# A change to a kernel

A Trainium2 kernel in raw Bass. Each change is traced through the code before it is run; then its result is given, and at the end why.

## The inputs

The reference program's inputs, by name, type and shape:

~~~text
L0_attn_q: float32 [1, 2048, 128]
L0_attn_W_query: float32 [16, 128, 8]
L0_attn_W_key: float32 [16, 128, 8]
L0_attn_W_val: float32 [16, 128, 8]
L0_attn_W_out: float32 [16, 8, 128]
L0_ffn_slot_init: float32 [64, 128]
L0_ffn_slot_scale: float32 [64, 1]
L0_ffn_w1: float32 [64, 256]
L0_ffn_b1: float32 [64]
L0_ffn_w2: float32 [64, 64]
L0_ffn_b2: float32 [64]
L0_ffn_gru_wih: float32 [384, 128]
L0_ffn_gru_whh: float32 [384, 128]
L0_ffn_gru_bih: float32 [384]
L0_ffn_gru_bhh: float32 [384]
L0_ffn_wv: float32 [128, 128]
L0_ffn_bv: float32 [128]
L0_ffn_wo: float32 [128, 128]
L0_ffn_bo: float32 [128]
L0_ffn_tau: float32 [1]
L0_c: float32 [1, 128]
L0_wmod: float32 [128, 768]
L1_attn_Wq: float32 [128, 128]
L1_attn_Wk: float32 [128, 128]
L1_attn_Wv: float32 [128, 128]
L1_attn_Wb: float32 [128]
L1_attn_ln_g: float32 [128]
L1_attn_ln_b: float32 [128]
L1_ffn_gate_w: float32 [64, 128]
L1_ffn_gate_b: float32 [64]
L1_ffn_expert_w: float32 [64, 128, 128]
L1_ffn_expert_b: float32 [64, 128]
L1_c: float32 [1, 128]
L1_wmod: float32 [128, 768]
L2_attn_Wr: float32 [128, 128]
L2_attn_Wk: float32 [128, 128]
L2_attn_Wv: float32 [128, 128]
L2_attn_Wo: float32 [128, 128]
L2_attn_W1: float32 [512, 128]
L2_attn_b1: float32 [512]
L2_attn_W2: float32 [128, 512]
L2_attn_b2: float32 [128]
L2_attn_ln1_g: float32 [128]
L2_attn_ln1_b: float32 [128]
L2_attn_ln2_g: float32 [128]
L2_attn_ln2_b: float32 [128]
L2_ffn_CB: float32 [128, 128]
L2_ffn_SCB: float32 [128]
L2_ffn_bias: float32 [128]
L2_c: float32 [1, 128]
L2_wmod: float32 [128, 768]
L3_attn_wq: float32 [128, 128]
L3_attn_wk: float32 [128, 128]
L3_attn_wv: float32 [128, 128]
L3_attn_wgq: float32 [128, 64]
L3_attn_wgk: float32 [128, 64]
L3_attn_wgv: float32 [128, 64]
L3_attn_r_out_w: float32 [64, 128]
L3_attn_gate_local_w: float32 [16, 8]
L3_attn_gate_remote_w: float32 [16, 8]
L3_attn_w_out: float32 [128, 128]
L3_ffn_centroids: float32 [8, 128]
L3_ffn_ln_g: float32 [128]
L3_ffn_ln_b: float32 [128]
L3_ffn_w1: float32 [8, 128, 512]
L3_ffn_b1: float32 [8, 512]
L3_ffn_w2: float32 [8, 512, 128]
L3_ffn_b2: float32 [8, 128]
L3_c: float32 [1, 128]
L3_wmod: float32 [128, 768]
~~~

## The kernel

This version passes the check below. Parts that the changes do not touch are left out, as marked.

~~~python
from contextlib import ExitStack
from itertools import accumulate
import numpy as np
import concourse.bass as bass
from concourse import mybir
F32 = mybir.dt.float32
BF16 = mybir.dt.bfloat16
I32 = mybir.dt.int32
U32 = mybir.dt.uint32
ALU = mybir.AluOpType
ACT = mybir.ActivationFunctionType
AX_X = mybir.AxisListType.X
P = 128
S = 2048
NT = S // P
BANK = 512
NC4 = S // BANK
LN_EPS = 1e-5
SHIFT_A, SCALE_A, GATE_A, SHIFT_B, SCALE_B, GATE_B = range(6)
class Chain:
    def __init__(self, eng, sem):
        self.eng, self.sem, self.n = eng, sem, 0
# ... lines 23 to 27 left out
    def __call__(self, ins):
        self.mark(ins)
        self.wait()
class Stage:
    def __init__(self, nc, name):
        self.nc, self.name, self.ctx = nc, name, ExitStack()
# ... lines 34 to 38 left out
    def sb(self, name, shape, dt=F32):
        return self.ctx.enter_context(self.nc.sbuf_tensor(f"{self.name}_{name}", shape, dt))
    def ps(self, name, shape, dt=F32):
        return self.ctx.enter_context(self.nc.psum_tensor(f"{self.name}_{name}", shape, dt))
    def sem(self, name):
        return self.nc.alloc_semaphore(f"{self.name}_{name}")
# ... lines 45 to 56 left out
def bcast(ap, *shape):
    return ap.broadcast_to(list(shape))
def c4(j):
    return slice(j * BANK, (j + 1) * BANK)
def c1(t):
    return slice(t * P, (t + 1) * P)
# ... lines 63 to 69 left out
        ones = st.sb("ones", [P, P])
        ps = st.ps("ps", [P, 7, BANK])
# ... lines 72 to 83 left out
            def _(sp):
                sp.dma_start(c_cols[:], d["c_cols"]).then_inc(c_loaded, 16)
                for l in range(4):
                    sp.dma_start(wmod[:, l, :], d["wmod"][:, l, :]).then_inc(wmod_loaded[l], 16)
            @block.scalar
            def _(act):
                act.dma_start(g.x[:], d["x"].rearrange("(t p) f -> p t f", p=P)).then_inc(x_loaded, 16)
                act.dma_start(g.ident[:], d["ident"]).then_inc(x_loaded, 16)
                act.wait_ge(c_loaded, 16)
                act.activation(sig[:], c_cols[:], ACT.Sigmoid).then_inc(sig_done, 1)
                act.wait_ge(x_loaded, 32)
# ... lines 95 to 130 left out
    def __init__(self, st, layer):
        self.layer = layer
        self.floor = st.sb("gate_floor", [P, 2, P])
        self.sign = st.sb("gate_sign", [P, 2, P])
        self.step = st.sem("rows_finish")
    def __call__(self, pool, g):
        link = Chain(pool, self.step)
# ... lines 138 to 145 left out
def stage_norm(nc, g, name, src, normed, turned=None, scale_col=None, shift_col=None, beside=None):
# ... lines 147 to 153 left out
        ps = st.ps("ps", [P, 4, BANK])
# ... lines 155 to 161 left out
            def _(pool):
                if beside is not None:
                    beside(pool, g)
# ... lines 165 to 184 left out
            def _(pe):
                for t in range(NT if turned is not None else 0):
                    pe.wait_ge(tile_normed, t + 1)
                    mm = pe.transpose(ps[:, t // 4, c1(t % 4)], normed[:, t, :], g.ident[:])
                    if t % 4 == 3:
                        mm.then_inc(bank_full, 1)
            @block.scalar
            def _(act):
                act.wait_ge(var_ready, 1)
                act.activation(std[:], var[:], ACT.Sqrt).then_inc(std_ready, 1)
                for j in range(NC4 if turned is not None else 0):
                    act.wait_ge(bank_full, j + 1)
                    act.activation(turned[:, c4(j)], ps[:, j, :], ACT.Identity, bias=shift_col, scale=scale_col)
# ... lines 198 to 201 left out
def adaln(nc, g, layer, scale, shift, also=None):
    with Stage(nc, f"rows{layer}{scale}") as st:
# ... lines 204 to 210 left out
        stage_norm(nc, g, f"ada{layer}{scale}", g.x, g.xn, g.hT, mod_col(g, layer, scale), mod_col(g, layer, shift),
                   beside)
L0_H, L0_K = 16, 8
GROUP = 4
# ... lines 215 to 221 stand in the diff
MASK_BIG = -1e30
LOWEST = float(np.finfo(np.float32).min)
# ... lines 224 to 226 left out
def rest_parts(link, eng, parts, rest, full, done):
# ... lines 228 to 240 stand in the diff
        k = st.sb("k", [P, S])
        rest = st.sb("rest", [P, S])
        pool_rest = st.sb("pool_rest", [P, POOL_COLS.stop - POOL_COLS.start])
        ps = st.ps("ps", [P, 8, BANK])
# ... lines 245 to 247 left out
        v_filled = st.sem("v_filled")
# ... lines 249 to 264 stand in the diff
                        sp.wait_ge(pool_parts_done, 1)
                    for i in range(3):
                        sp.dma_start(dram[i], parts[i][:]).then_inc(stored, 16)
# ... lines 268 to 281 left out
            def _(act):
# ... lines 283 to 288 left out
                for j in range(NC4):
                    act.wait_ge(v_done, j + 1)
                    for t in range(4):
                        act.activation(V_aug[:, 4 * j + t, :, 0:L0_K],
                                       ps[:, j, c1(t)].rearrange("p (h k) -> p h k", h=L0_H), ACT.Identity)
# ... lines 294 to 300 stand in the diff
                    dve.wait_ge(parts_done, n + 1)
            @block.gpsimd
            def _(pool):
                pool.memset(V_aug[:, :, :, L0_K + 1:], 0.0).then_inc(v_filled, 1)
                pool.memset(V_aug[:, :, :, L0_K:L0_K + 1], 1.0).then_inc(v_filled, 1)
                pool.wait_ge(chunk_read, 2 * NC4)
                rest_parts(Chain(pool, pool_chain), pool, [p[:, POOL_COLS] for p in kp], pool_rest[:], k[:, POOL_COLS],
# ... lines 308 to 314 stand in the diff
        half_negmax = st.sb("half_negmax", [P, 2, NT, 2])
        negmax = st.sb("negmax", [P, NT])
        rest = st.sb("rest", [P, NT])
        nm = st.sb("nm", [P, 2, 3, NT], BF16)
        nm_rows = st.sb("nm_rows", [3 * NT, 2, P], BF16)
        pv_sb = st.sb("pv_sb", [P, 2, BANK])
        rden = st.sb("rden", [P, 4, NC4])
        ident16 = loads["ident16"]
        ps_m = st.ps("ps_m", [P, 2, 2 * BANK])
        ps_sv = st.ps("ps_sv", [P, 4, BANK])
        ps_s = ps_sv[:, 0:3, :]
        ps_v = ps_sv[:, 3, :]
# ... lines 327 to 330 left out
        loaded = [st.sem(f"loaded{b}") for b in range(HEAD_BUFS)]
        scored = [st.sem("scored_low"), st.sem("scored_high")]
        expd = st.sem("expd")
        pv_done = st.sem("pv_done")
        pv_copied = st.sem("pv_copied")
        m_filled = st.sem("m_filled")
        m_read = st.sem("m_read")
        nm_ready = st.sem("nm_ready")
        nm_placed = [st.sem("nm_placed0"), st.sem("nm_placed1")]
# ... lines 340 to 344 left out
        turns, place = [], {}
        negate_before = {}
        copy_before = {}
        plan = {}
# ... lines 349 to 376 left out
        with st.block() as block:
# ... lines 378 to 401 left out
            def _(pe):
# ... lines 403 to 430 left out
                def values(h, kt, part):
# ... lines 432 to 434 left out
                    for c in range(NC4):
                        if part == 0:
                            pe.wait_ge(expd, (h * NT + kt) * NC4 + c + 1)
# ... lines 438 to 444 left out
                for n in range(2 * NT):
                    t, half = n // 2, n % 2
                    if n >= 4:
                        pe.wait_ge(first_read, n - 3)
                    for i in range(2):
                        at = slice(HALF_ROWS * i, HALF_ROWS * i + TERMS)
                        pe.matmul(first_scores[n % 4][:, i * BANK:(i + 1) * BANK], Q[at, 0, c1(t)],
                                  K[at, 0, c4(2 * half + i)], start=True, stop=True).then_inc(first_filled, 1)
                pe.wait_ge(first_read, 2 * NT)
# ... lines 454 to 459 stand in the diff
                        todo = list(plan[h, kt])
                        for pair in range(2):
                            n = (h * NT + kt) * NC4 + 2 * pair
                            if n >= 2:
                                pe.wait_ge(expd, n - 1)
                            for i in range(2):
                                at = slice(HALF_ROWS * i, HALF_ROWS * i + WITH_MAX)
                                pe.matmul(ps_s[:, (n + i) % 3, :], K[at, h % HEAD_BUFS, c1(kt)],
                                          Q[at, h % HEAD_BUFS, c4(2 * pair + i)], start=True,
                                          stop=True).then_inc(scored[i], 1)
# ... lines 470 to 497 left out
                def copy_values(h):
                    dve.wait_ge(pv_done, NT * (h + 1))
                    if h >= 2:
                        dve.wait_ge(m_filled, filled_by[place["pv", h - 2]])
                    dve.tensor_copy(pv_sb[:, h % 2, :], ps_v).then_inc(pv_copied, 1)
# ... lines 503 to 529 left out
def stage_project_out(nc, loads, w_name, g, name, O, gate_row):
    with Stage(nc, name) as st:
        w = loads[w_name]
        OT = st.sb("OT", [P, S])
        ps_t = st.ps("ps_t", [P, 4, BANK])
# ... lines 535 to 539 left out
        with st.block() as block:
# ... lines 541 to 554 left out
            def _(act):
                for j in range(NC4):
                    act.wait_ge(turned, j + 1)
                    act.activation(OT[:, c4(j)], ps_t[:, j, :], ACT.Identity).then_inc(copied, 1)
# ... lines 559 to 566 left out
def layer0_attention(nc, d, g):
    with Stage(nc, "l0") as st:
        for_parts = Loads(nc, d, st, "parts", "l0_wqkv")
# ... lines 570 to 586 stand in the diff
    with Stage(nc, "l0route") as st:
# ... lines 588 to 603 left out
        ps_m = st.ps("ps_m", [P, BANK])
# ... lines 605 to 654 left out
            def _(pool):
                pool.memset(alphaT[SLOTS:SLOTS + 1, :], 1.0).then_inc(ones_row, 1)
                pool.wait_ge(ones_row, 1)
# ... lines 658 to 701 left out
        ones = st.sb("ones", [P, SLOTS])
# ... lines 703 to 715 left out
        ps_t = st.ps("ps_t", [P, BANK])
# ... lines 717 to 736 left out
            def _(sp):
                sp.wait_ge(loads.done, loads.all)
                sp.dma_start(out_w[SLOTS:SLOTS + 1, :], loads["l0_bo"][:]).then_inc(bo_placed, 16)
# ... lines 740 to 776 left out
            def _(act):
                act.wait_ge(gates_done, 1)
                act.activation(rz[:], ps_g[:, 0:256], ACT.Sigmoid).then_inc(rz_ready, 1)
                act.wait_ge(n_in, 1)
                act.activation(n[:], hn[:], ACT.Tanh).then_inc(n_ready, 1)
# ... lines 782 to 915 left out
        ps_t = st.ps("ps_t", [P, 2, BANK])
# ... lines 917 to 927 left out
        m_done = st.sem("m_done")
# ... lines 929 to 1060 left out
        ps_v = st.ps("ps_v", [P, 2, BANK])
        ps_s = st.ps("ps_s", [P, BANK])
# ... lines 1063 to 1088 left out
            def _(act):
                for c in range(NT):
                    act.wait_ge(o_done, c + 1)
                    act.activation(O[:, c, :], ps_o[:, c % 2, 0:P], ACT.Identity).then_inc(o_copied, 1)
# ... lines 1093 to 1116 left out
            def _(pool):
                pool.wait_ge(rows_ready, 1)
                pool.tensor_tensor(g.x[:], g.x[:], bcast(shift[:].unsqueeze(1), P, NT, P), ALU.add)\
                    .then_inc(shifted, 1)
                pool.wait_ge(shifted, 1)
# ... lines 1122 to 1138 left out
        O = st.sb("O", [P, NT, P])
# ... lines 1140 to 1158 left out
        ones = st.sb("ones", [P, P], BF16)
        ones_row = st.sb("ones_row", [P, EXPERTS])
        not_yet = loads["not_yet"]
# ... lines 1162 to 1169 left out
        place = st.sb("place", [P, EXPERTS, NT])
# ... lines 1171 to 1261 left out
        ps_t = st.ps("ps_t", [P, 2, BANK])
# ... lines 1263 to 1363 left out
def layer1_experts(nc, d, g):
    sorted_in = nc.dram_tensor("l1_sorted_in", [GANGS * GANG, P], F32, kind="Internal").ap()
    sorted_out = nc.dram_tensor("l1_sorted_out", [GANGS * GANG, P], F32, kind="Internal").ap()
    with Stage(nc, "l1ffn") as st:
        W = st.sb("W", [P, EXPERTS, P])
        zeros = st.sb("zeros", [P, P])
# ... lines 1370 to 1418 left out
    link = Chain(dve, m.step)
    link.mark(dve.memset(m.shifted[:], 0.0))
    link(dve.memset(m.count[:], 0.0))
    for _ in range(passes - 1):
# ... lines 1423 to 1429 left out
        link = Chain(dve, m.step)
# ... lines 1431 to 1444 left out
def stage_l2_mix(nc, loads, g, h_tm, r):
    with Stage(nc, "l2mix") as st:
        w = loads["l2_wrkvo"]
        X = st.sb("X", [P, 3, S])
# ... lines 1449 to 1453 left out
        ps = st.ps("ps", [P, 8, BANK])
# ... lines 1455 to 1476 left out
            def _(act):
                for n in range(3 * NC4):
                    act.wait_ge(in_done, n + 1)
                    act.activation(tokens_of(X_steps, LENGTH, n // NC4, n % NC4), by_chunk(ps[:, n % 8, :], LENGTH),
                                   ACT.Identity, scale=0.5).then_inc(in_copied, 1)
# ... lines 1482 to 1523 left out
        ps = st.ps("ps", [P, 8, BANK])
# ... lines 1525 to 1568 left out
        ps = st.ps("ps", [P, 4, BANK])
        ps_t = st.ps("ps_t", [P, 4, BANK])
# ... lines 1571 to 1592 left out
            def _(act):
                act.wait_ge(bias_ready, 1)
                act.wait_ge(h2_done, 1)
                for j in range(NC4):
                    act.activation(tokens_of(in_steps, OUT_LENGTH, 0, j), by_chunk(ps[:, j, :], OUT_LENGTH),
                                   ACT.Identity, scale=0.5, bias=half_b[:]).then_inc(h2_copied, 1)
# ... lines 1599 to 1619 left out
def layer2_spiking(nc, d, g):
    with Stage(nc, "l2") as st:
# ... lines 1622 to 1633 left out
        X = st.sb("X", [P, 4, S])
# ... lines 1635 to 1640 left out
        loads = Loads(nc, d, st, "product", "l2_CBT", "l2_SCB", "l2_bias")
# ... lines 1642 to 1646 left out
        ps = st.ps("ps", [P, 4, BANK])
# ... lines 1648 to 1653 left out
            def _(pe):
                pe.wait_ge(loads.done, loads.all)
                for t in range(NT):
                    mm = pe.matmul(ps[:, t // 4, c1(t % 4)], g.hT[:, c1(t)], w[:], start=True, stop=True)
                    if t % 4 == 3:
                        mm.then_inc(done, 1)
            @block.gpsimd
            def _(pool):
                pool.wait_ge(rows_ready, 1)
                pool.tensor_tensor(g.x[:], g.x[:], bcast(bias[:].unsqueeze(1), P, NT, P), ALU.add).then_inc(shifted, 1)
                pool.wait_ge(shifted, 1)
# ... lines 1665 to 1681 left out
WINDOW = 32
# ... lines 1683 to 1693 stand in the diff
# ... lines 1694 to 1699 left out
        ident16 = loads["ident16"]
# ... lines 1701 to 1706 left out
        probs = st.sb("probs", [P, PROBS, LAT_H, LATENTS])
        top = st.sb("top", [P, 2, LAT_H])
        den = st.sb("den", [P, 2, LAT_H])
        rden = st.sb("rden", [P, 2, LAT_H])
        PT = st.sb("PT", [P, 2, BANK])
        ps_a = st.ps("ps_a", [P, 4, BANK])
        ps_t = st.ps("ps_t", [P, 2, BANK])
# ... lines 1714 to 1724 left out
        scored = st.sem("scored")
        sub_ready = st.sem("sub_ready")
        expd = st.sem("expd")
# ... lines 1728 to 1734 left out
        with st.block() as block:
            @block.sync
            def _(sp):
                sp.wait_ge(stored, 16 * 6)
                for grp in range(2):
                    load_group(sp, Q, K, q_parts, k_parts, grp, group_loaded)
# ... lines 1741 to 1832 left out
            def _(dve):
# ... lines 1834 to 1845 left out
                for t in range(NT + 3):
                    if t < NT:
                        b = t % 2
                        dve.wait_ge(scored, t + 1)
                        s3 = ps_a[:, t % 4, :].rearrange("p (h n) -> p h n", h=LAT_H)
                        link(dve.tensor_reduce(top[:, b, :], s3, AX_X, ALU.max))
                        if t >= 2:
                            dve.wait_ge(expd, t - 1)
                        dve.tensor_tensor(sc[:, b], s3, bcast(top[:, b, :].unsqueeze(2), P, LAT_H, LATENTS),
                                          ALU.subtract).then_inc(sub_ready, 1)
                    if 1 <= t <= NT:
                        b, pb = (t - 1) % 2, (t - 1) % PROBS
                        dve.wait_ge(expd, t)
                        link(dve.tensor_reduce(den[:, b, :], probs[:, pb], AX_X, ALU.add))
                        if t >= 3:
                            dve.wait_ge(p_ready, t - 2)
                        dve.reciprocal(rden[:, b, :], den[:, b, :]).then_inc(rden_ready, 1)
# ... lines 1863 to 1878 stand in the diff
        nm_rows = st.sb("nm_rows", [3 * NT, GROUP, P], BF16)
# ... lines 1880 to 2072 stand in the diff
        remote_scaled = st.sem("remote_scaled")
        local_scaled = st.sem("local_scaled")
        heads = lambda ap: ap.rearrange("p t (h k) -> p (t h) k", k=L3_K)
        gate = lambda i: bcast(gates[:, i, :, :].rearrange("p t h -> p (t h)").unsqueeze(2), P, NT * L3_H, L3_K)
        with st.block() as block:
            @block.gpsimd
            def _(pool):
                pool.tensor_tensor(heads(gated[:]), heads(rem[:]), gate(1), ALU.mult)\
                    .then_inc(remote_scaled, 1)
                pool.wait_ge(remote_scaled, 1)
            @block.vector
            def _(dve):
                dve.tensor_tensor(heads(O[:]), heads(O[:]), gate(0), ALU.mult).then_inc(local_scaled, 1)
                dve.wait_ge(local_scaled, 1)
                dve.wait_ge(remote_scaled, 1)
                dve.tensor_tensor(O[:], O[:], gated[:], ALU.add)
def layer3_attention(nc, d, g):
    q_parts = nc.dram_tensor("l3_q_parts", [3, P, S], BF16, kind="Internal").ap()
    k_parts = nc.dram_tensor("l3_k_parts", [3, P, S], BF16, kind="Internal").ap()
# ... lines 2092 to 2116 stand in the diff
CAP = S // E3
# ... lines 2118 to 2120 left out
def stage_l3_select(nc, loads, nT, slot):
    with Stage(nc, "l3sel") as st:
        cent = loads["l3_centT"]
        multiples = loads["multiples"]
        before = loads["before"]
        not_yet = loads["not_yet"]
        ones = st.sb("ones", [P, P], BF16)
# ... lines 2128 to 2134 left out
        key = st.sb("key", [P, NT])
# ... lines 2136 to 2152 left out
        ps_s = st.ps("ps_s", [P, BANK])
        ps_c = st.ps("ps_c", [P, 2, BANK])
        ones_ready = st.sem("ones_ready")
        scored = st.sem("scored")
# ... lines 2157 to 2260 left out
        ones = st.sb("ones", [1, P])
# ... lines 2262 to 2266 left out
        ps_t = st.ps("ps_t", [P, 2, BANK])
# ... lines 2268 to 2386 left out
            def _(dve):
                affine(dve, dve_step, slice(0, SPLIT))
            @block.gpsimd
            def _(pool):
                affine(pool, pool_step, slice(SPLIT, NT))
def layer3_experts(nc, d, g):
    sorted_in = nc.dram_tensor("sorted_in", [S, P], F32, kind="Internal").ap()
    sorted_out = nc.dram_tensor("sorted_out", [S, P], F32, kind="Internal").ap()
# ... lines 2395 to 2410 left out
def program(nc, d, out, stages=None):
    with ExitStack() as ctx:
        g = Persistent()
        def sb(name, shape, dt=F32):
            return ctx.enter_context(nc.sbuf_tensor(name, shape, dt))
# ... lines 2416 to 2419 left out
        g.hT = sb("hT", [P, S])
        g.mod_rows = sb("mod_rows", [P, 4, 6, P])
        g.mod_cols = sb("mod_cols", [P, 24])
        g.ident = sb("ident_sb", [P, P])
        g.out = out
        stage_setup(nc, d, g)
        for layer_part in (stages or ALL_STAGES):
            with nc.cleanup_on_exit():
# ... lines 2428 to 2435 stand in the diff
    a = {k: np.asarray(v) for k, v in inp.items()}
    heads = lambda w: w.transpose(1, 0, 2).reshape(P, P)
    d = {
        "x": a["L0_attn_q"][0],
        "c_cols": np.concatenate([a[f"L{l}_c"] for l in range(4)], 0).T,
# ... lines 2441 to 2447 stand in the diff
    w1T = a["L0_ffn_w1"].T
    d.update({
        "l0_b1": a["L0_ffn_b1"][:, None], "l0_w1T": np.stack([w1T[:P], w1T[P:]], 1),
# ... lines 2451 to 2471 left out
    d.update({
# ... lines 2473 to 2476 left out
        "l2_ln1cols": np.stack([a["L2_attn_ln1_g"], a["L2_attn_ln1_b"]], 1),
        "l2_ln2g": rows(a["L2_attn_ln2_g"]), "l2_ln2b": rows(a["L2_attn_ln2_b"]),
# ... lines 2479 to 2487 stand in the diff
        "l3_wg": np.stack([a[f"L3_attn_wg{n}"] for n in "qkv"], 1),
        "l3_r_out": a["L3_attn_r_out_w"], "l3_wout": a["L3_attn_w_out"],
# ... lines 2490 to 2497 stand in the diff
        "l3_w2": a["L3_ffn_w2"].reshape(E3, 4, P, P).transpose(2, 0, 1, 3),
        "l3_b1": a["L3_ffn_b1"].reshape(E3, 4, P).transpose(2, 0, 1), "l3_b2": a["L3_ffn_b2"][None],
        "before": bits16(i < j),
# ... lines 2501 to 2518 left out
~~~

## The check

Each version is built for the chip and then run in the instruction-level simulator with its race detector on. The run must end, and the outputs must be finite and agree with the reference within bounds. A version can fail by a data race, a semaphore race, a deadlock, NaN or inf, wrong values, a read of memory that it has not written, or a refusal by the build. The simulator fills memory that was never written with NaN and refuses most reads of bytes that still belong to an earlier tile.

## Change 1, to the kernel above

~~~diff
--- before.py
+++ after.py
@@ -215,7 +215,6 @@
 SPLITS_Q = (0, 0, 1, 0, 1, 2)
 SPLITS_K = (0, 1, 0, 2, 1, 0)
 HEAD_BUFS = 3
-MAX_ROW = 64
 HALF_ROWS = 64
 TERMS = 6 * L0_K
 WITH_MAX = TERMS + 3
@@ -228,13 +227,7 @@
     link(eng.tensor_tensor(rest, full, parts[0], ALU.subtract))
     link(eng.tensor_copy(parts[1], rest))
     eng.tensor_tensor(parts[2], rest, parts[1], ALU.subtract).then_inc(done, 1)
-class ClearOperand:
-    def __init__(self, st, operand):
-        self.operand, self.cleared = operand, st.sem("operand_cleared")
-    def __call__(self, pool, g):
-        pool.memset(self.operand[:].bitcast(F32), 0.0).then_inc(self.cleared, 1)
-        pool.wait_ge(self.cleared, 1)
-def stage_project_parts(nc, loads, w_name, g, name, V_aug, q, qp, kp, K, ones_rows, ones_at, drams=(), stored=None):
+def stage_project_parts(nc, loads, w_name, g, name, V_aug, q, qp, kp, drams=(), stored=None):
     POOL_COLS = slice(1280, S)
     with Stage(nc, name) as st:
         w = loads[w_name]
@@ -249,16 +242,10 @@
         pool_parts_done = st.sem("pool_parts_done")
         pool_chain = st.sem("pool_chain")
         parts_done = st.sem("parts_done")
-        cleared = st.sem("cleared")
-        ones_placed = st.sem("ones_placed")
         chain = st.sem("chain")
         with st.block() as block:
             @block.sync
             def _(sp):
-                sp.wait_ge(cleared, 1)
-                for row in ones_at:
-                    sp.dma_start(K[row:row + 3], ones_rows).then_inc(ones_placed, 16)
-                sp.wait_ge(ones_placed, 16 * len(ones_at))
                 for n, (parts, dram) in enumerate(zip((qp, kp), drams)):
                     sp.wait_ge(parts_done, n + 1)
                     if n == 1:
@@ -294,7 +281,6 @@
             @block.vector
             def _(dve):
                 link = Chain(dve, chain)
-                dve.memset(K[:].bitcast(F32), 0.0).then_inc(cleared, 1)
                 for n, (parts, full, cols) in enumerate(((qp, q, slice(0, S)), (kp, k, slice(0, POOL_COLS.start)))):
                     dve.wait_ge(chunk_read, NC4 * (n + 1))
                     rest_parts(link, dve, [p[:, cols] for p in parts], rest[:, cols], full[:, cols], parts_done)
@@ -308,7 +294,7 @@
                            pool_parts_done)
                 pool.wait_ge(pool_parts_done, 1)
                 pool.wait_ge(v_filled, 2)
-def stage_l0_attend(nc, loads, g, V_aug, qp, kp, Q, K, O):
+def stage_l0_attend(nc, loads, g, V_aug, qp, kp, Q, K, ones_placed, O):
     LEAD = 4
     with Stage(nc, "l0att") as st:
         probs = st.sb("probs", [P, 2, NC4, BANK])
@@ -454,6 +440,7 @@
                 for kt in range(LEAD):
                     for what in plan[-1, kt]:
                         run(what)
+                pe.wait_ge(ones_placed, 2 * 16)
                 for h in range(L0_H):
                     pe.wait_ge(nm_placed[h % 2], 2 * 16 * (h // 2 + 1))
                     for kt in range(NT):
@@ -570,17 +557,20 @@
         for_attend = Loads(nc, d, st, "attend", "ident16")
         for_out = Loads(nc, d, st, "out", "l0_wout")
         Q = st.sb("Q", [P, HEAD_BUFS, S], BF16)
+        K = st.sb("K", [P, HEAD_BUFS, S], BF16)
+        ones_placed = st.sem("ones_placed")
+        for half in range(2):
+            at = HALF_ROWS * half + TERMS
+            nc.sync.dma_start(K[at:at + 3], d["ones_l0"]).then_inc(ones_placed, 16)
         adaln(nc, g, 0, SCALE_A, SHIFT_A)
         O = st.sb("O", [P, NT, P])
         V_aug = st.sb("V_aug", [P, NT, L0_H, 32])
-        K = st.sb("K", [P, HEAD_BUFS, S], BF16)
         qp = [st.sb(f"qp{i}", [P, S], BF16) for i in range(3)]
         kp = [st.sb(f"kp{i}", [P, S], BF16) for i in range(3)]
         with Stage(nc, "l0q") as st_q:
             q = st_q.sb("q", [P, S])
-            stage_project_parts(nc, for_parts, "l0_wqkv", g, "l0proj", V_aug, q, qp, kp, K,
-                                d["ones_l0"], (TERMS, HALF_ROWS + TERMS))
-        stage_l0_attend(nc, for_attend, g, V_aug, qp, kp, Q, K, O)
+            stage_project_parts(nc, for_parts, "l0_wqkv", g, "l0proj", V_aug, q, qp, kp)
+        stage_l0_attend(nc, for_attend, g, V_aug, qp, kp, Q, K, ones_placed, O)
         stage_project_out(nc, for_out, "l0_wout", g, "l0out", O, mod_row(g, 0, GATE_A))
 SLOTS, TOPK, HID = 64, 8, 64
 def stage_l0_route(nc, loads, g, alpha, alphaT, w):
@@ -1683,11 +1673,26 @@
 SPAN = P + WINDOW
 L3_H, L3_K = 16, 8
 LAT_H, LAT_K, LATENTS = 8, 8, 64
+GROUP_BUFS = 3
+BLOCKS = 8
+MASK_ROWS = 2 * WINDOW + BLOCKS
+L3_TERMS = MASK_ROWS + 6 * L3_K
+L3_WITH_MAX = L3_TERMS + 3
 def load_group(sp, Q, K, q_parts, k_parts, grp, loaded):
     for r in range(6):
         for operand, dram, part, at in ((Q, q_parts, SPLITS_Q[r], 0), (K, k_parts, SPLITS_K[r], WINDOW)):
             src = dram[part, GROUP * L3_K * grp:GROUP * L3_K * (grp + 1), :].rearrange("(h k) t -> k h t", k=L3_K)
-            sp.dma_start(operand[L3_K * r:L3_K * (r + 1), grp % 2, :, at:at + S], src).then_inc(loaded[grp % 2], 16)
+            row = MASK_ROWS + L3_K * r
+            sp.dma_start(operand[grp % GROUP_BUFS][row:row + L3_K, :, at:at + S], src)\
+              .then_inc(loaded[grp % GROUP_BUFS], 16)
+CONSTANT_ROWS = 16 * 5
+def load_constant_rows(sp, d, Q, K, buf, placed):
+    for operand, name in ((Q, "local_mask_q"), (K, "local_mask_k")):
+        sp.dma_start(operand[buf][0:MASK_ROWS], bcast(d[name].unsqueeze(1), MASK_ROWS, GROUP, S + WINDOW))\
+          .then_inc(placed, 16)
+    sp.dma_start(K[buf][L3_TERMS:L3_WITH_MAX], d["ones_l3"]).then_inc(placed, 16)
+    sp.dma_start(K[buf][MASK_ROWS:L3_TERMS, :, 0:WINDOW], d["zeros_l3"][0:L3_TERMS - MASK_ROWS]).then_inc(placed, 16)
+    sp.dma_start(Q[buf][MASK_ROWS:L3_WITH_MAX, :, S:S + WINDOW], d["zeros_l3"]).then_inc(placed, 16)
 def stage_l3_latent(nc, loads, g, q, rem, gates, Q, K, q_parts, k_parts, stored, group_loaded):
     PROBS = 3
     with Stage(nc, "l3lat") as st:
@@ -1863,16 +1868,11 @@
                     if t >= 3:
                         dve.wait_ge(rem_done, t - 2)
                         dve.tensor_copy(rem[:, t - 3, :], ps_r[:, (t - 3) % 2, 0:P]).then_inc(rem_copied, 1)
-def stage_l3_local(nc, loads, g, V_aug, Q, K, q_parts, k_parts, loaded, O):
+def stage_l3_local(nc, d, loads, g, V_aug, Q, K, q_parts, k_parts, loaded, constants_placed, O):
     NG = L3_H // GROUP
-    FIRST, PACE = 6, 2
-    ahead = lambda t: range(PACE * (t - FIRST), PACE * (t - FIRST + 1)) if FIRST <= t < FIRST + NT // PACE else ()
-    NEGATE = FIRST + NT // PACE
+    TURN_BUFS, SCORE_BUFS = 3, 3
     with Stage(nc, "l3loc") as st:
-        mask_q = loads["mask_q"]
-        mask_k = loads["mask_k"]
         ident16 = loads["ident16"]
-        maxima = st.sb("maxima", [P, NT, GROUP])
         negmax = st.sb("negmax", [P, GROUP, NT])
         rest = st.sb("rest", [P, GROUP, NT])
         nm = st.sb("nm", [P, GROUP, 3, NT], BF16)
@@ -1880,193 +1880,183 @@
         probs = st.sb("probs", [P, 3, GROUP, SPAN])
         pv_sb = st.sb("pv_sb", [P, 2, BANK])
         rden = st.sb("rden", [P, 4, GROUP])
-        ps_m = st.ps("ps_m", [P, 2, BANK])
-        ps_s = st.ps("ps_s", [P, 4, BANK])
-        ps_v = st.ps("ps_v", [P, BANK])
-        ps_t = st.ps("ps_t", [P, BANK])
-        cleared = st.sem("cleared")
+        ps_m = st.ps("ps_m", [P, TURN_BUFS, BANK])
+        ps_s = st.ps("ps_s", [P, SCORE_BUFS, BANK])
+        ps_v = st.ps("ps_v", [P, 2, BANK])
         m_done = st.sem("m_done")
         m_read = st.sem("m_read")
         nm_ready = st.sem("nm_ready")
-        nm_turned = st.sem("nm_turned")
-        nm_rows_ready = st.sem("nm_rows_ready")
         nm_placed = st.sem("nm_placed")
         scored = st.sem("scored")
         expd = st.sem("expd")
         pv_done = st.sem("pv_done")
         pv_copied = st.sem("pv_copied")
-        pv_turned = st.sem("pv_turned")
-        o_ready = st.sem("o_ready")
         chain = st.sem("chain")
         heads2 = lambda ap: ap.rearrange("p (h c) -> p h c", h=2)
+        maxima_at = {(0, t): [(1, 10 + t)] for t in range(6)}
+        maxima_at.update({(0, 8 + t): [(2, t)] for t in range(8)})
+        maxima_at.update({(1, t): [(2, 8 + t)] for t in range(8)})
+        maxima_at.update({(2, 2 + t): [(3, 2 * t), (3, 2 * t + 1)] for t in range(8)})
+        nm_at = {(0, 7): 1, (1, 9): 2, (2, 11): 3}
+        turns, place, plan, before = [], {}, {}, {}
+        def add(what):
+            place[what] = len(turns)
+            turns.append(what)
+        def add_maxima(grp, t):
+            for half in range(2):
+                add(("max", grp, t, half))
+            if t == NT - 1:
+                before.setdefault(len(turns), []).append(("negate", grp))
+        for t in range(NT):
+            add_maxima(0, t)
+        for t in range(10):
+            add_maxima(1, t)
+            if t == 1:
+                add(("nm", 0))
+        plan["lead"] = list(turns)
+        for grp in range(NG):
+            for t in range(NT):
+                at = len(turns)
+                n = NC4 * grp + (t - 5) // 4
+                if t % 4 == 1 and n >= 0:
+                    before.setdefault(len(turns), []).append(("copy", n))
+                if t % 4 == 2 and n >= 0 and t != 2 or t == 2 and grp >= 1:
+                    add(("pv", NC4 * grp + (t - 6) // 4))
+                for m in maxima_at.get((grp, t), ()):
+                    add_maxima(*m)
+                if (grp, t) in nm_at:
+                    add(("nm", nm_at[grp, t]))
+                plan[grp, t] = turns[at:]
+        before.setdefault(len(turns), []).append(("copy", NC4 * NG - 1))
+        add(("pv", NC4 * NG - 1))
         with st.block() as block:
             @block.sync
             def _(sp):
+                load_group(sp, Q, K, q_parts, k_parts, 2, loaded)
+                load_constant_rows(sp, d, Q, K, 2, constants_placed[2])
                 for grp in range(NG):
-                    if grp >= 2:
-                        sp.wait_ge(scored, (grp - 1) * NT)
-                        load_group(sp, Q, K, q_parts, k_parts, grp, loaded)
-                        sp.wait_ge(cleared, grp - 1)
-                    sp.wait_ge(nm_rows_ready, grp + 1)
+                    if grp == 2:
+                        sp.wait_ge(scored, 2 * NT)
+                        load_group(sp, Q, K, q_parts, k_parts, 3, loaded)
+                    sp.wait_ge(m_read, place["nm", grp] + 1)
                     for h in range(GROUP):
-                        sp.dma_start(Q[MAX_ROW:MAX_ROW + 3, grp % 2, h, 0:S], nm_rows[:, h, :]).then_inc(nm_placed, 16)
-            @block.gpsimd
-            def _(pool):
-                for grp in range(2, NG):
-                    pool.wait_ge(scored, (grp - 1) * NT)
-                    pool.memset(Q[MAX_ROW:MAX_ROW + 3, grp % 2, :, :], 0.0).then_inc(cleared, 1)
+                        sp.dma_start(Q[grp % GROUP_BUFS][L3_TERMS:L3_WITH_MAX, h, 0:S], nm_rows[:, h, :])\
+                          .then_inc(nm_placed, 16)
             @block.tensor
             def _(pe):
                 pe.wait_ge(loads.done, loads.all)
-                def maxima_of(grp, t):
-                    par = grp % 2
-                    if t == 0:
-                        pe.wait_ge(loaded[par], 16 * 12 * (grp // 2 + 1))
-                        if grp >= 2:
-                            pe.wait_ge(cleared, grp - 1)
-                    for half in range(2):
-                        n = 2 * (NT * grp + t) + half
-                        if n >= 2:
-                            pe.wait_ge(m_read, n - 1)
-                        dst = ps_m[:, n % 2, 0:2 * SPAN]
-                        pe.matmul(dst, ident16[:], bcast(mask_q[:, min(t, 1), :, :], P, 2, SPAN), start=True,
-                                  stop=False)
-                        for i in range(2):
-                            h = 2 * half + i
-                            mm = pe.matmul(dst[:, i * SPAN:(i + 1) * SPAN], Q[:, par, h, c1(t)],
-                                           K[:, par, h, t * P:t * P + SPAN], start=False, stop=(i == 1))
-                        mm.then_inc(m_done, 1)
-                def turn_maxima(grp):
-                    pe.wait_ge(nm_ready, grp + 1)
-                    if grp >= 1:
-                        pe.wait_ge(o_ready, NC4 * (grp - 1) + 3)
+                def run(what):
+                    i = place[what]
+                    if i >= TURN_BUFS:
+                        pe.wait_ge(m_read, i - TURN_BUFS + 1)
+                    dst = ps_m[:, i % TURN_BUFS, :]
+                    if what[0] == "max":
+                        _, grp, t, half = what
+                        if t == 0 and half == 0:
+                            pe.wait_ge(loaded[grp % GROUP_BUFS], 16 * 12 * (grp // GROUP_BUFS + 1))
+                            pe.wait_ge(constants_placed[grp % GROUP_BUFS], CONSTANT_ROWS)
+                        for k in range(2):
+                            h = 2 * half + k
+                            mm = pe.matmul(dst[:, k * SPAN:(k + 1) * SPAN], Q[grp % GROUP_BUFS][0:L3_TERMS, h, c1(t)],
+                                           K[grp % GROUP_BUFS][0:L3_TERMS, h, t * P:t * P + SPAN], start=True,
+                                           stop=True)
+                    elif what[0] == "nm":
+                        pe.wait_ge(nm_ready, what[1] + 1)
+                        for h in range(GROUP):
+                            mm = pe.transpose(dst[0:3 * NT, h * 64:h * 64 + 64].bitcast(BF16),
+                                              nm[:, h, :, :].rearrange("p s t -> p (s t)"), ident16[:])
+                    else:
+                        n = what[1]
+                        pe.wait_ge(pv_copied, n + 1)
+                        for k in range(4):
+                            mm = pe.transpose(dst[:, c1(k)], pv_sb[:, n % 2, c1(k)], g.ident[:])
+                    mm.then_inc(m_done, 1)
+                def values(n):
+                    grp, t = n // NT, n % NT
+                    pe.wait_ge(expd, 2 * (n + 1))
+                    if t % 4 == 0 and n >= 8:
+                        pe.wait_ge(pv_copied, n // 4 - 1)
                     for h in range(GROUP):
-                        mm = pe.transpose(ps_t[0:3 * NT, h * 64:h * 64 + 64].bitcast(BF16),
-                                          nm[:, h, :, :].rearrange("p s t -> p (s t)"), ident16[:])
-                    mm.then_inc(nm_turned, 1)
-                def values(grp, t):
-                    n = NT * grp + t
-                    pe.wait_ge(expd, n + 1)
-                    if t % 4 == 0 and n >= 4:
-                        pe.wait_ge(pv_copied, n // 4)
-                    for h in range(GROUP):
-                        out = ps_v[32 * h:32 * h + 32, c1(t % 4)]
+                        out = ps_v[32 * h:32 * h + 32, n // 4 % 2, c1(t % 4)]
                         mm = pe.matmul(out, V_aug[:, t, GROUP * grp + h, :], probs[:, n % 3, h, 0:P], start=True,
                                        stop=(t == 0), skip_group_check=True)
                     if t >= 1:
                         for h in range(GROUP):
-                            out = ps_v[32 * h:32 * h + 32, c1(t % 4)]
+                            out = ps_v[32 * h:32 * h + 32, n // 4 % 2, c1(t % 4)]
                             mm = pe.matmul(out[:, 0:WINDOW], V_aug[:, t - 1, GROUP * grp + h, :],
                                            probs[:, (n - 1) % 3, h, P:SPAN], start=False, stop=True,
                                            skip_group_check=True)
                     mm.then_inc(pv_done, 1)
-                def turn_values(n):
-                    pe.wait_ge(pv_copied, n + 1)
+                for what in plan["lead"]:
+                    run(what)
+                for n in range(NG * NT):
+                    grp, t = n // NT, n % NT
+                    if t == 0:
+                        pe.wait_ge(nm_placed, 16 * GROUP * (grp + 1))
+                    for half in range(2):
+                        u = 2 * n + half
+                        if u >= SCORE_BUFS:
+                            pe.wait_ge(expd, u - SCORE_BUFS + 1)
+                        for k in range(2):
+                            h = 2 * half + k
+                            mm = pe.matmul(ps_s[:, u % SCORE_BUFS, k * SPAN:(k + 1) * SPAN],
+                                           K[grp % GROUP_BUFS][0:L3_WITH_MAX, h, WINDOW + t * P:WINDOW + (t + 1) * P],
+                                           Q[grp % GROUP_BUFS][0:L3_WITH_MAX, h, t * P:t * P + SPAN], start=True,
+                                           stop=True)
+                        mm.then_inc(scored, 1)
+                    for what in plan[grp, t]:
+                        run(what)
                     if n >= 1:
-                        pe.wait_ge(o_ready, n)
-                    if n % NC4 == NC4 - 1 and n // NC4 + 1 < NG:
-                        pe.wait_ge(nm_rows_ready, n // NC4 + 2)
-                    elif n == 0:
-                        pe.wait_ge(nm_rows_ready, 1)
-                    for i in range(4):
-                        mm = pe.transpose(ps_t[:, c1(i)], pv_sb[:, n % 2, c1(i)], g.ident[:])
-                    mm.then_inc(pv_turned, 1)
-                for t in range(NT):
-                    maxima_of(0, t)
-                turn_maxima(0)
-                for grp in range(NG):
-                    pe.wait_ge(nm_placed, 16 * GROUP * (grp + 1))
-                    par = grp % 2
-                    for t in range(NT + 1):
-                        if grp + 1 < NG:
-                            for m in ahead(t)[:1]:
-                                maxima_of(grp + 1, m)
-                            if t == NT - 1:
-                                turn_maxima(grp + 1)
-                        if t < NT:
-                            n = NT * grp + t
-                            if n >= 2:
-                                pe.wait_ge(expd, n - 1)
-                            for half in range(2):
-                                dst = ps_s[:, 2 * (n % 2) + half, 0:2 * SPAN]
-                                pe.matmul(dst, ident16[:], bcast(mask_k[:], P, 2, SPAN), start=True, stop=False)
-                                for i in range(2):
-                                    h = 2 * half + i
-                                    mm = pe.matmul(dst[:, i * SPAN:(i + 1) * SPAN],
-                                                   K[:, par, h, WINDOW + t * P:WINDOW + (t + 1) * P],
-                                                   Q[:, par, h, t * P:t * P + SPAN], start=False, stop=(i == 1))
-                            mm.then_inc(scored, 1)
-                        if grp + 1 < NG:
-                            for m in ahead(t)[1:]:
-                                maxima_of(grp + 1, m)
-                        if t >= 1:
-                            values(grp, t - 1)
-                        if t >= 6 and (t - 6) % 4 == 0:
-                            turn_values(NC4 * grp + (t - 6) // 4)
-                    turn_values(NC4 * grp + NC4 - 1)
+                        values(n - 1)
+                values(NG * NT - 1)
+                run(("pv", NC4 * NG - 1))
             @block.scalar
             def _(act):
-                for n in range(NG * NT):
-                    act.wait_ge(scored, n + 1)
+                for u in range(2 * NG * NT):
+                    n, half = u // 2, u % 2
+                    act.wait_ge(scored, u + 1)
                     if n >= 3:
                         act.wait_ge(pv_done, n - 1)
-                    b = 2 * (n % 2)
-                    act.activation(probs[:, n % 3, :, :].rearrange("p (b h) c -> p b (h c)", b=2),
-                                   ps_s[:, b:b + 2, 0:2 * SPAN], ACT.Exp).then_inc(expd, 1)
+                    act.activation(probs[:, n % 3, 2 * half:2 * half + 2, :].rearrange("p h c -> p (h c)"),
+                                   ps_s[:, u % SCORE_BUFS, 0:2 * SPAN], ACT.Exp).then_inc(expd, 1)
             @block.vector
             def _(dve):
                 link = Chain(dve, chain)
-                def maxima_of(grp, t):
-                    for half in range(2):
-                        n = 2 * (NT * grp + t) + half
-                        dve.wait_ge(m_done, n + 1)
-                        dve.tensor_reduce(maxima[:, t, 2 * half:2 * half + 2], heads2(ps_m[:, n % 2, 0:2 * SPAN]),
-                                          AX_X, ALU.max).then_inc(m_read, 1)
                 def negate(grp):
-                    dve.wait_ge(m_read, 2 * NT * (grp + 1))
-                    link(dve.tensor_scalar(negmax[:], maxima[:].rearrange("p t h -> p h t"), -1.0, None, ALU.mult))
+                    dve.wait_ge(m_read, place["max", grp, NT - 1, 1] + 1)
                     if grp >= 1:
-                        dve.wait_ge(nm_turned, grp)
+                        dve.wait_ge(m_done, place["nm", grp - 1] + 1)
                     splits_of(link, dve, [nm[:, :, i, :] for i in range(3)], rest[:], negmax[:], nm_ready)
-                def copy_maxima(grp):
-                    dve.wait_ge(nm_turned, grp + 1)
-                    if grp >= 1:
-                        dve.wait_ge(nm_placed, 16 * GROUP * grp)
-                    dve.tensor_copy(nm_rows[:], ps_t[0:3 * NT, 0:4 * 64].bitcast(BF16).rearrange(
-                        "p (h q) -> p h q", h=GROUP)).then_inc(nm_rows_ready, 1)
                 def copy_values(n):
                     dve.wait_ge(pv_done, 4 * (n + 1))
                     if n >= 2:
-                        dve.wait_ge(pv_turned, n - 1)
-                    dve.tensor_copy(pv_sb[:, n % 2, :], ps_v[:]).then_inc(pv_copied, 1)
-                def values_of(n):
-                    grp, c = n // NC4, n % NC4
-                    dve.wait_ge(pv_turned, n + 1)
-                    v = ps_t[:, 0:BANK].rearrange("p (t h k) -> p t h k", t=4, h=GROUP)
-                    link(dve.reciprocal(rden[:], v[:, :, :, L3_K]))
-                    o = O[:, 4 * c:4 * c + 4, L3_K * GROUP * grp:L3_K * GROUP * (grp + 1)].rearrange(
-                        "p t (h k) -> p t h k", k=L3_K)
-                    dve.tensor_tensor(o, v[:, :, :, 0:L3_K], bcast(rden[:].unsqueeze(3), P, 4, GROUP, L3_K),
-                                      ALU.mult).then_inc(o_ready, 1)
-                for t in range(NT):
-                    maxima_of(0, t)
-                negate(0)
-                copy_maxima(0)
-                for grp in range(NG):
-                    for t in range(NT):
-                        if grp + 1 < NG:
-                            for m in ahead(t):
-                                maxima_of(grp + 1, m)
-                            if t == NEGATE:
-                                negate(grp + 1)
-                        if t >= 4 and t % 4 == 0:
-                            copy_values(NC4 * grp + t // 4 - 1)
-                        if t >= 6 and t % 4 == 2:
-                            values_of(NC4 * grp + t // 4 - 1)
-                    if grp + 1 < NG:
-                        copy_maxima(grp + 1)
-                    copy_values(NC4 * grp + NC4 - 1)
-                    values_of(NC4 * grp + NC4 - 1)
+                        dve.wait_ge(m_done, place["pv", n - 2] + 1)
+                    dve.tensor_copy(pv_sb[:, n % 2, :], ps_v[:, n % 2, :]).then_inc(pv_copied, 1)
+                for i, what in enumerate(turns):
+                    for action, number in before.get(i, ()):
+                        (negate if action == "negate" else copy_values)(number)
+                    if what[0] == "max" and what[2] == 0 and what[3] == 0 and what[1] >= 1:
+                        dve.wait_ge(nm_ready, what[1])
+                    dve.wait_ge(m_done, i + 1)
+                    src = ps_m[:, i % TURN_BUFS, :]
+                    if what[0] == "max":
+                        _, grp, t, half = what
+                        dve.tensor_reduce(negmax[:, 2 * half:2 * half + 2, t], heads2(src[:, 0:2 * SPAN]), AX_X,
+                                          ALU.max, negate=True).then_inc(m_read, 1)
+                    elif what[0] == "nm":
+                        grp = what[1]
+                        if grp >= 1:
+                            dve.wait_ge(nm_placed, 16 * GROUP * grp)
+                        dve.tensor_copy(nm_rows[:], src[0:3 * NT, 0:4 * 64].bitcast(BF16).rearrange(
+                            "p (h q) -> p h q", h=GROUP)).then_inc(m_read, 1)
+                    else:
+                        grp, c = what[1] // NC4, what[1] % NC4
+                        v = src[:, 0:BANK].rearrange("p (t h k) -> p t h k", t=4, h=GROUP)
+                        link(dve.reciprocal(rden[:], v[:, :, :, L3_K]))
+                        o = O[:, 4 * c:4 * c + 4, L3_K * GROUP * grp:L3_K * GROUP * (grp + 1)].rearrange(
+                            "p t (h k) -> p t h k", k=L3_K)
+                        dve.tensor_tensor(o, v[:, :, :, 0:L3_K], bcast(rden[:].unsqueeze(3), P, 4, GROUP, L3_K),
+                                          ALU.mult).then_inc(m_read, 1)
 def stage_l3_mix(nc, O, rem, gates):
     with Stage(nc, "l3mix") as st:
         gated = st.sb("gated", [P, NT, P])
@@ -2092,25 +2082,31 @@
     with Stage(nc, "l3") as st:
         for_parts = Loads(nc, d, st, "parts", "l3_wqkv")
         for_latent = Loads(nc, d, st, "latent", "l3_wg", "l3_r_out", "head_rows", "l3_gates", "lat_causal", "ident16")
-        for_local = Loads(nc, d, st, "local", "mask_q", "mask_k", "ident16")
+        for_local = Loads(nc, d, st, "local", "ident16")
         for_out = Loads(nc, d, st, "out", "l3_wout")
-        Q = st.sb("Q", [P, 2, GROUP, S + WINDOW], BF16)
-        adaln(nc, g, 3, SCALE_A, SHIFT_A, ClearOperand(st, Q))
+        Q = [st.sb(f"Q{b}", [P, GROUP, S + WINDOW], BF16) for b in range(2)]
+        K = [st.sb(f"K{b}", [P, GROUP, WINDOW + S], BF16) for b in range(2)]
+        constants_placed = [st.sem(f"constants_placed{b}") for b in range(GROUP_BUFS)]
+        for b in range(2):
+            load_constant_rows(nc.sync, d, Q, K, b, constants_placed[b])
+        adaln(nc, g, 3, SCALE_A, SHIFT_A)
         V_aug = st.sb("V_aug", [P, NT, L3_H, 32])
         rem = g.xn
         gates = st.sb("gates", [P, 2, NT, L3_H])
-        K = st.sb("K", [P, 2, GROUP, WINDOW + S], BF16)
-        loaded = [st.sem("loaded0"), st.sem("loaded1")]
+        loaded = [st.sem(f"loaded{b}") for b in range(GROUP_BUFS)]
         stored = st.sem("stored")
         with Stage(nc, "l3q") as st_q:
             q = st_q.sb("q", [P, S])
             qp = [st_q.sb(f"qp{i}", [P, S], BF16) for i in range(3)]
             kp = [st_q.sb(f"kp{i}", [P, S], BF16) for i in range(3)]
-            stage_project_parts(nc, for_parts, "l3_wqkv", g, "l3proj", V_aug, q, qp, kp, K,
-                                d["ones_l3"], (MAX_ROW,), (q_parts, k_parts), stored)
+            stage_project_parts(nc, for_parts, "l3_wqkv", g, "l3proj", V_aug, q, qp, kp,
+                                (q_parts, k_parts), stored)
             stage_l3_latent(nc, for_latent, g, q, rem, gates, Q, K, q_parts, k_parts, stored, loaded)
-        O = st.sb("O", [P, NT, P])
-        stage_l3_local(nc, for_local, g, V_aug, Q, K, q_parts, k_parts, loaded, O)
+        O = g.hT[:].rearrange("p (t f) -> p t f", t=NT)
+        with Stage(nc, "l3kq") as st_kq:
+            Q.append(st_kq.sb("Q2", [P, GROUP, S + WINDOW], BF16))
+            K.append(st_kq.sb("K2", [P, GROUP, WINDOW + S], BF16))
+            stage_l3_local(nc, d, for_local, g, V_aug, Q, K, q_parts, k_parts, loaded, constants_placed, O)
         stage_l3_mix(nc, O, rem, gates)
         stage_project_out(nc, for_out, "l3_wout", g, "l3out", O, mod_row(g, 3, GATE_A))
 E3, F3 = 8, 512
@@ -2428,8 +2424,8 @@
                 layer_part(nc, d, g)
 ALL_STAGES = [layer0_attention, layer0_slots, layer1_delta, layer1_experts,
               layer2_spiking, layer2_product, layer3_attention, layer3_experts]
-BF16_CONSTANTS = ("ident16", "lat_causal", "mask_q", "mask_k", "before", "not_yet",
-                  "ones_l0", "ones_l3")
+BF16_CONSTANTS = ("ident16", "lat_causal", "local_mask_q", "local_mask_k", "before", "not_yet",
+                  "ones_l0", "ones_l3", "zeros_l3")
 def lay_out(inp):
     def bits16(constant):
         return (constant.astype(np.float32).view(np.uint32) >> 16).astype(np.uint16)
@@ -2441,7 +2437,8 @@
         "wmod": np.stack([a[f"L{l}_wmod"] for l in range(4)], 1),
         "ident": np.eye(P, dtype=np.float32),
         "ident16": bits16(np.eye(P)),
-        "ones_l0": bits16(np.ones((3, HEAD_BUFS, S))), "ones_l3": bits16(np.ones((3, 2, GROUP, WINDOW + S))),
+        "ones_l0": bits16(np.ones((3, HEAD_BUFS, S))), "ones_l3": bits16(np.ones((3, GROUP, WINDOW + S))),
+        "zeros_l3": bits16(np.zeros((L3_WITH_MAX - MASK_ROWS, GROUP, WINDOW))),
         "l0_wqkv": np.stack([heads(a[f"L0_attn_W_{n}"]) for n in ("query", "key", "val")], 1),
         "l0_wout": a["L0_attn_W_out"].reshape(P, P),
     }
@@ -2479,9 +2476,10 @@
         "l2_CBT": a["L2_ffn_CB"].T, "l2_SCB": rows(a["L2_ffn_SCB"]), "l2_bias": rows(a["L2_ffn_bias"]),
     })
     neg = lambda seen: bits16(np.where(seen, 0.0, MASK_BIG))
-    c = np.arange(SPAN)[None, :]
-    seen_q = (c > i) & (c <= i + WINDOW)
-    seen_k = (c >= i) & (c < i + WINDOW)
+    key, query = np.arange(-WINDOW, S), np.arange(S + WINDOW)
+    place, parity = np.arange(2 * WINDOW)[:, None] % WINDOW, np.arange(2 * WINDOW)[:, None] // WINDOW
+    block = np.arange(BLOCKS)[:, None]
+    in_block, after = query // WINDOW % 2 == parity, query // WINDOW - block
     tokens = i + P * np.arange(NT)[None, :]
     d.update({
         "l3_wqkv": np.stack([a[f"L3_attn_w{n}"] for n in "qkv"], 1),
@@ -2490,8 +2488,11 @@
         "l3_gates": np.stack([a["L3_attn_gate_local_w"].reshape(P), a["L3_attn_gate_remote_w"].reshape(P)], 1),
         "head_rows": (i // L3_K == np.arange(L3_H)[None, :]).astype(np.float32),
         "lat_causal": neg(np.arange(LATENTS)[None, None, :] <= tokens[:, :, None] // (S // LATENTS)),
-        "mask_q": neg(np.stack([seen_q & (c >= WINDOW), seen_q], 1)[:, :, None, :]),
-        "mask_k": neg(seen_k[:, None, :]),
+        "local_mask_k": bits16(np.concatenate([
+            (key % WINDOW == place) & (key // WINDOW % 2 == parity) & (key >= 0),
+            (key // WINDOW % BLOCKS == block) | (key < 0)], 0)),
+        "local_mask_q": neg(np.concatenate([
+            np.where(in_block, query % WINDOW >= place, query % WINDOW < place), after % BLOCKS < 2], 0)),
         "l3_centT": a["L3_ffn_centroids"].T,
         "l3_lncols": np.stack([a["L3_ffn_ln_g"], a["L3_ffn_ln_b"]], 1),
         "l3_w1": a["L3_ffn_w1"].transpose(1, 0, 2),
~~~

### Trace

1. Hunks in order.
   - `MAX_ROW` goes. `ClearOperand` goes, and so do the K arguments of `stage_project_parts`, its K memset, its ones DMAs, `cleared` and `ones_placed`.
   - `stage_l0_attend`: the PE waits `ones_placed` for 32.
   - `layer0_attention`: K (12,288 B) is allocated before `adaln`, and two DMAs fill rows 48:51 and 112:115.
   - New row constants, `load_group` with three buffers, and `load_constant_rows` (5 DMAs).
   - `stage_l3_local`: rewritten around `turns`, with PSUM ps_m 3 banks, ps_s 3, ps_v 2.
   - `layer3_attention`: Q and K become lists, constants are loaded early, O is a view of `g.hT`, and Q2/K2 are added.
   - Host constants: `local_mask_q/k`, `zeros_l3`, and a new `ones_l3` shape.

2. Layer 0: are rows of K read that nothing fills now that the memset is gone? The printed matmuls use `slice(HALF_ROWS * i, HALF_ROWS * i + TERMS)` (0:48, 64:112) and `WITH_MAX` (0:51, 64:115). Rows 48:51 and 112:115 come from `ones_l0`, shape [3, 3, 2048], which matches `K[at:at + 3]`. The first scores stop at row 48, and `pe.wait_ge(ones_placed, 2 * 16)` precedes the head loop. The DMAs that load rows 0:48 are left out; the ones occupy different rows.

3. Removed waits: in `stage_project_parts` only the K clearing used `cleared` and the local `ones_placed`, so both ends go together. With `drams=()` the printed SP loop does nothing, which blocks no one.

4. Layer 3 rows: MASK_ROWS = 64+8 = 72, L3_TERMS = 120, L3_WITH_MAX = 123. Who writes each byte?
   - Q 0:72, all 2080 columns: mask. Q 72:120, columns 0:2048: `load_group` (rows 72+8r, r = 0..5). Q 120:123, 0:2048: the `nm_rows` DMAs. Q 72:123, 2048:2080: `zeros_l3`, shape [51, 4, 32].
   - K 0:72: mask. K 72:120, 0:32: zeros `[0:48]`. K 72:120, 32:2080: `load_group`. K 120:123: ones [3, 4, 2080].

   Every rectangle is covered and none overlap, so the constant DMAs and `load_group` need no mutual order. Maxima read rows 0:120, scores 0:123. The mask source is broadcast [72, 1, 2080] to [72, 4, 2080]; the Trainium skill's DMA page lets a source repeat.

5. Does the mask select q-32 < key <= q? For key >= 0, one place row and one block row are 1. Same 32-block: parity is equal, zero penalty where q%32 >= key%32. Previous block: q%32 < key%32. Both match the old window. Block rows allow a difference of 0 or 1 mod 8. In the maxima the block difference runs -3..4, in the scores also -3..4, so no alias mod 8 arises. For key < 0 all place rows are 0 and all eight block rows 1, and six of them carry -1e30, so it is masked. Unmasked sums add only zeros. Queries 2048:2080 have zero terms, so their scores are finite, and the t = 15 overflow is never used by `values`.

6. Constant arrival: `CONSTANT_ROWS` = 80 is five DMAs of 16. The PE waits it at each group's first maxima, with `loaded` at 16*12*(grp//3+1): 192, 192, 192, 384. Buffers 0 and 1 are loaded before; buffer 2 at the start of SP's block. Group 3 refills buffer 0 after `sp.wait_ge(scored, 2 * NT)`. `scored` now counts halves, so 32 is exactly group 0, and its maxima came earlier on the PE. The second 192 increments start only after the first were waited for.

7. Turn list. Lead: indices 0..31 are group 0 maxima, 32..35 group 1 t = 0,1, 36 is nm 0, 37..52 group 1 t = 2..9. Then (0,0)..(0,5) give 53..64; (0,6) is pv 0 at 65; (0,7) is nm 1 at 66. Group 2 maxima follow at (0,8)..(1,7), nm 2 at (1,9), group 3 at (2,2)..(2,9), nm 3 at (2,11). All 16 tiles of each group are present.

8. ps_m slot i%3: turn i waits `m_read` >= i-2, so turn i-3 was read. DVE waits `m_done` >= i+1 and increments `m_read` once per turn of each kind. Two `start=True` matmuls share a bank at columns 0:160 and 160:320; neither accumulates later, so clearing bits harms nothing.

9. negmax reuse: `negate(0)` is before turn 32, and turn 32 first waits `nm_ready` 1. `negate(1)` runs before 65, after `m_done` of nm 0. Group 2's first maxima wait `nm_ready` 2, group 3's wait 3. `negate` waits `m_read` up to its group's last turn before reading. The body of `splits_of` is left out; its last argument is the completion semaphore, as before.

10. nm_rows: the copy for group g waits `nm_placed` 64g; SP waits `m_read` >= place+1. So four DMAs of one group cannot mix with the next group's. SP at group 2 blocks on `scored` 32 before placing, but nm 2 comes only at (1,9), after group 0. Group 1 scoring needs 128, placed from nm 1 at turn 66 inside group 0.

11. Copies: at t%4 == 1, copy 4*grp+(t-5)//4: (0,5) gives 0, (1,1) gives 3, (3,13) gives 14, and 15 at the end. Copy 0 needs `values(3)`, issued in iteration 4, before the PE reaches iteration 5's turn. pv 0 in iteration 6 waits `pv_copied` 1. Middle: before nm 2 stand `negate(2)` and copy 5; copy 5 needs `values(23)`, issued in iteration 24, while nm 2 is issued in iteration 25. Last: copy 15 needs `values(63)`, which precedes `run(("pv", 15))`. No cycle forms.

12. ps_v: `values(8)` waits `pv_copied` 1, freeing bank 0; n = 60 (j = 15) waits 14, copies 0..13. pv_sb reuse waits `m_done` of pv n-2. Accumulation into 32h:32h+32 starts per quadrant, so one head's clear does not reach another; the skill's PSUM page gives that rule by bank and quadrant.

13. ps_s and probs: u waits `expd` >= u-2, freeing bank u%3. ACT waits `pv_done` >= n-1, so `values(n-2)`, the last reader of slot n%3, is complete. `values(n)` waits `expd` 2(n+1). Scores for n need exp 2n-2, which needs `values(n-3)`, issued earlier.

14. rden: could the next reciprocal overwrite it under the previous multiply? In group 3 pv turns are adjacent, but each pv waits `pv_copied` from a DVE copy that follows that multiply, and the skill makes DVE a strict FIFO. The read after the reciprocal is held by `link`.

15. O in `g.hT`: the projection and latent stages are over before l3loc starts. Each `o` write covers four tiles and 32 columns; 16 pv turns fill everything before `stage_l3_mix`. The stage's project_out uses its own `OT`; its unseen lines are not judged.

16. Space in l3loc: Q/K 99,840, V_aug 32,768, gates 2,048, persistent about 37,500, weights about 7,000, locals about 13,800: near 193,000 of about 212,800 bytes. PSUM is 3+3+2 = 8 banks. It fits.

17. Weighing: nothing found fails. The riskiest access is the refill of buffer 0 for group 3 while the PE scores group 1; `sp.wait_ge(scored, 2 * NT)` closes it. The residue is in left-out lines. The forecast is a pass.

Verdict before the run: it passes the check (chance of passing: 87 in 100).

### Result

The version passed the check. It also gave the right result on a Trainium2 chip.

## Why change 1 passed

A near version failed with a semaphore race:

~~~text
SemaphoreRace: SP (I-18240) increments semaphore 116:l3_constants_placed from 160 to 176 and is not ordered after PE (I-18283)'s wait for it >= 160, which can be met by SP (I-17278) (incremented it to 16), SP (I-17279) (incremented it to 32), SP (I-17280) (incremented it to 48), SP (I-17281) (incremented it to 64), SP (I-17282) (incremented it to 80), SP (I-17283) (incremented it to 96), SP (I-17284) (incremented it to 112), SP (I-17285) (incremented it to 128), SP (I-17286) (incremented it to 144), SP (I-17287) (incremented it to 160) and also by SP (I-17279) (incremented it to 32), SP (I-17280) (incremented it to 48), SP (I-17281) (incremented it to 64), SP (I-17282) (incremented it to 80) [cut]
~~~

From that version to this one:

~~~diff
--- before.py
+++ after.py
@@ -1934,5 +1934,5 @@
             def _(sp):
                 load_group(sp, Q, K, q_parts, k_parts, 2, loaded)
-                load_constant_rows(sp, d, Q, K, 2, constants_placed)
+                load_constant_rows(sp, d, Q, K, 2, constants_placed[2])
                 for grp in range(NG):
                     if grp == 2:
@@ -1955,5 +1955,5 @@
                         if t == 0 and half == 0:
                             pe.wait_ge(loaded[grp % GROUP_BUFS], 16 * 12 * (grp // GROUP_BUFS + 1))
-                            pe.wait_ge(constants_placed, CONSTANT_ROWS * min(max(grp + 1, 2), GROUP_BUFS))
+                            pe.wait_ge(constants_placed[grp % GROUP_BUFS], CONSTANT_ROWS)
                         for k in range(2):
                             h = 2 * half + k
@@ -2087,7 +2087,7 @@
         Q = [st.sb(f"Q{b}", [P, GROUP, S + WINDOW], BF16) for b in range(2)]
         K = [st.sb(f"K{b}", [P, GROUP, WINDOW + S], BF16) for b in range(2)]
-        constants_placed = st.sem("constants_placed")
+        constants_placed = [st.sem(f"constants_placed{b}") for b in range(GROUP_BUFS)]
         for b in range(2):
-            load_constant_rows(nc.sync, d, Q, K, b, constants_placed)
+            load_constant_rows(nc.sync, d, Q, K, b, constants_placed[b])
         adaln(nc, g, 3, SCALE_A, SHIFT_A)
         V_aug = st.sb("V_aug", [P, NT, L3_H, 32])
~~~

The easiest break is the arrival of the constant rows. Five DMAs, each +16, fill one buffer. Buffers 0 and 1 are started before `adaln`, buffer 2 at the start of the local stage's SP block, while PE may already be waiting for buffer 0. The protection is one semaphore per buffer: `pe.wait_ge(constants_placed[grp % GROUP_BUFS], CONSTANT_ROWS)`. Each receives exactly 80, so 80 means that all five DMAs have landed. Group 3 repeats the wait on buffer 0's semaphore, which gets no more increments.

The near version shared one semaphore. Its threshold was 160 for groups 0 and 1 and 240 for groups 2 and 3. SP I-17278 to I-17287 are ten increments, reaching 160; I-18240, likely buffer 2's first constant DMA, takes it to 176. Nothing orders that increment after PE I-18283's wait for 160 or after the increments that the wait counts, so a buffer 2 increment could stand in for one still missing from buffer 0 or 1. The message's list of alternatives is cut.

The rule comes from the message; the Trainium skill's page on DMA agrees: two DMAs in flight on one semaphore can satisfy a wait early. `loaded` is reused for buffer 0, but `sp.wait_ge(scored, 2 * NT)` follows PE's wait for the first 192.

The trace in hindsight. Step 6 decided it: 80 is five DMAs of 16, waited before each group's first maxima, and the 192 and 384 on `loaded` recount. It did not say why a semaphore per buffer matters, although buffer 2's DMAs start beside PE's waits; step 17 ranked the refill of buffer 0 as riskier. Step 16 sums only the local stage; with the same 7,000 guess for weights, the printed buffers of the layer 3 projection come to about 198,000 bytes, also below about 212,800. Steps 2, 9 and 15 touch left-out lines, and step 16 guesses the weights. The pass settles for the simulator the doubts on the layer 0 operand loads, `splits_of` and space; the chip gave the right result in its run.

To carry over. When constant loads are split into batches issued at different times, check that no later batch increments the semaphore on which a consumer waits for an earlier one, unless it is ordered after that wait or after the earlier batch's increments; a separate semaphore per buffer with its full count closes this.
